# A change to a kernel

A Trainium2 kernel in Tile. Each change is traced through the code before it is run; then its result is given, and at the end why.

## The inputs

From the reference program:

~~~python
kernel_name = 'mk_conv_preact_d1_conv_nchw128_9bf02f'
def setup_inputs(seed: int = 0):
    np.random.seed(seed)
    _w = jnp.asarray
    def _rec_inputs():
        import jax
        import jax.numpy as jnp
        _gk = jax.random.key(seed)
        x = -0.000296 + 1 * jax.random.normal(jax.random.fold_in(_gk, 1), (160, 128, 32, 32), jnp.float32)
        return x
    x = _rec_inputs()
    def _L0_conv_setup():
        import jax, jax.numpy as jnp
        import numpy as np
        N = 5
        IN_CH = 128
        OUT_CH = 128
        K = 3
        STRIDE = 1
        PAD = 1
        RES_DENOS = (3.0, 5.0)
        def _ste_floor(v):
            return v + jax.lax.stop_gradient(jnp.floor(v) - v)
        key = jax.random.key(seed)
        kx, ku = jax.random.split(key)
        D = IN_CH * OUT_CH * K * K
        x = jax.random.normal(kx, (160, IN_CH, 32, 32), dtype=jnp.float32)
        U = jax.random.normal(ku, (N, D), dtype=jnp.float32) * jnp.sqrt(2.0 / D).astype(jnp.float32)
        return {'x': x, 'U': U}
    _L0_conv_all = _L0_conv_setup()
    _L0_conv_in = {k: v for k, v in _L0_conv_all.items() if k in ('U', )}
    del _L0_conv_all
    return {
        "x": x,
        "L0_conv_U": _L0_conv_in["U"],
    }
~~~

## The kernel

This version passes the check below.

~~~python
from contextlib import ExitStack
import concourse.bass as bass
import concourse.tile as tile
from concourse import bass_isa, mybir
from concourse._compat import with_exitstack
from concourse.masks import make_identity
F32 = mybir.dt.float32
I32 = mybir.dt.int32
MM = mybir.dt.float16
ALU = mybir.AluOpType
AX = mybir.AxisListType
PSUM = bass.MemoryType.PSUM
N_SETS = 5
GROUP = 4
TAPS = 9
EPS = 1e-5
NB = 4
SCALE = 512.0
WIDEST = 128.0
ROUND = 12582912.0
class Steps:
    def __init__(self, nc, pool, us):
        self.nc = nc
        P = nc.NUM_PARTITIONS
        def col(tag, dt=F32):
            return pool.tile([P, 1], dt, tag=tag, name=tag)
        ext = pool.tile([P, 2, N_SETS], F32, tag="ext", name="ext")
        for n in range(N_SETS):
            nc.vector.tensor_reduce(ext[:, 0, n : n + 1], us[n], AX.X, ALU.max)
            nc.vector.tensor_reduce(ext[:, 1, n : n + 1], us[n], AX.X, ALU.min, negate=True)
        ext1 = pool.tile([P, 2], F32, tag="ext1", name="ext1")
        nc.vector.tensor_reduce(ext1, ext, AX.X, ALU.max)
        extg = pool.tile([P, 2], F32, tag="extg", name="extg")
        nc.gpsimd.partition_all_reduce(extg, ext1, P, bass_isa.ReduceOp.max)
        def divide_exact(tag, a, m):
            q0, rem, q1 = col(tag + "q0"), col(tag + "rem"), col(tag)
            nc.vector.tensor_scalar_mul(q0, a, 1.0 / m)
            nc.vector.scalar_tensor_tensor(rem, q0, -(m - 1.0), a, ALU.mult, ALU.add)
            nc.vector.tensor_sub(rem, rem, q0)
            nc.vector.scalar_tensor_tensor(q1, rem, 1.0 / m, q0, ALU.mult, ALU.add)
            return q1
        def parts(tag, s):
            r, nr, hi, lo = col(tag + "r"), col(tag + "nr"), col(tag + "hi"), col(tag + "lo")
            nc.vector.reciprocal(r, s)
            nc.vector.tensor_scalar_mul(nr, r, -1.0)
            nc.vector.tensor_single_scalar(
                hi.bitcast(I32), s.bitcast(I32), -4096, op=ALU.bitwise_and
            )
            nc.vector.tensor_sub(lo, s, hi)
            return r, nr, hi, lo
        span = col("span")
        nc.vector.tensor_add(span, extg[:, 0:1], extg[:, 1:2])
        self.s1 = divide_exact("s1", span, 3.0)
        self.s2 = divide_exact("s2", self.s1, 5.0)
        self.parts1 = parts("s1", self.s1)
        self.parts2 = parts("s2", self.s2)
        self.s2z = col("s2z")
        nc.vector.tensor_scalar_mul(self.s2z, self.s2, 1.0 / SCALE)
        big, far = col("big"), col("far")
        self.far = col("fari", I32)
        nc.vector.tensor_reduce(big, extg, AX.X, ALU.max)
        nc.vector.scalar_tensor_tensor(far, span, WIDEST, big, ALU.mult, ALU.is_lt)
        nc.vector.tensor_copy(self.far, far)
    def floor_div(self, k, v, n, t, parts):
        nc = self.nc
        r, nr, hi, lo = parts
        nc.vector.tensor_scalar(n, v, r, ROUND, ALU.mult, ALU.add)
        nc.vector.tensor_scalar_add(n, n, -ROUND)
        nc.vector.scalar_tensor_tensor(t, n, hi, v, ALU.mult, ALU.subtract)
        nc.vector.scalar_tensor_tensor(t, n, lo, t, ALU.mult, ALU.add)
        nc.vector.scalar_tensor_tensor(t, t, nr, n, ALU.mult, ALU.add)
        nc.vector.tensor_tensor(t, t, n, ALU.is_lt)
        nc.vector.tensor_sub(k, n, t)
    def quantise(self, pool, un, n):
        nc = self.nc
        FW = un.shape[1]
        nn, tt, k1, k2, v1 = (
            pool.tile([nc.NUM_PARTITIONS, FW], F32, tag=tag, name=f"{tag}_{n}")
            for tag in ("nn", "tt", "k1", "k2", "v1")
        )
        self.floor_div(k1, un, nn, tt, self.parts1)
        nc.vector.tensor_scalar_mul(v1, k1, self.s1)
        nc.vector.tensor_sub(un, un, v1)
        self.floor_div(k2, un, nn, tt, self.parts2)
        return k1, k2, v1
def group_mean_matrix(nc, pool):
    P = nc.NUM_PARTITIONS
    gavg = pool.tile([P, P // GROUP, GROUP], F32, tag="gavg", name="gavg")
    nc.gpsimd.memset(gavg, 1.0 / GROUP)
    nc.gpsimd.affine_select(
        out=gavg, in_=gavg, compare_op=ALU.is_ge, fill=0.0, base=0,
        pattern=[[-GROUP, P // GROUP], [0, GROUP]], channel_multiplier=1,
    )
    nc.gpsimd.affine_select(
        out=gavg, in_=gavg, compare_op=ALU.is_ge, fill=0.0, base=GROUP - 1,
        pattern=[[GROUP, P // GROUP], [0, GROUP]], channel_multiplier=-1,
    )
    return gavg.rearrange("p g k -> p (g k)")
def group_statistics(nc, small, psum, gavg, mhalf, images, scale, name):
    P = nc.NUM_PARTITIONS
    nb = len(images)
    half = images[0].shape[1] // 2
    mv = small.tile([P, nb, 2], F32, tag="mv", name=f"mv{name}")
    for j, image in enumerate(images):
        st = small.tile([P, 2, 6], F32, tag="st", name=f"st{name}_{j}")
        for h in range(2):
            nc.vector.bn_stats(st[:, h, :], image[:, h * half : (h + 1) * half])
        nc.vector.bn_aggr(mv[:, j, :], st)
    pg = psum.tile([P, 2, nb], F32, tag="pg", name=f"pg{name}")
    nc.tensor.matmul(pg[:, 0, :], gavg, mv[:, :, 0], start=True, stop=True)
    gm = small.tile([P, nb], F32, tag="gm", name=f"gm{name}")
    nc.vector.tensor_copy(gm, pg[:, 0, :])
    dv = small.tile([P, nb], F32, tag="dv", name=f"dv{name}")
    nc.vector.tensor_sub(dv, mv[:, :, 0], gm)
    nc.vector.tensor_mul(dv, dv, dv)
    nc.vector.tensor_add(dv, dv, mv[:, :, 1])
    nc.tensor.matmul(pg[:, 1, :], gavg, dv, start=True, stop=True)
    ve = small.tile([P, nb], F32, tag="ve", name=f"ve{name}")
    nc.vector.tensor_scalar_add(ve, pg[:, 1, :], EPS)
    rstd = small.tile([P, nb], F32, tag="rstd", name=f"rstd{name}")
    nc.gpsimd.tensor_tensor(rstd, ve, mhalf, ALU.pow)
    if scale != 1.0:
        nc.vector.tensor_scalar_mul(rstd, rstd, scale)
    return gm, rstd
def general_path(tc, keep, steps, x, u, out):
    nc = tc.nc
    IMGS, C, H, W = x.shape
    P = nc.NUM_PARTITIONS
    FW = C * TAPS
    xv = x.rearrange("(b n) c h w -> n c b (h w)", n=N_SETS)
    ov = out.rearrange("(b n) c h w -> n c b (h w)", n=N_SETS)
    uv = u.rearrange("n (o f) -> n o f", o=C)
    far = nc.values_load(steps.far[0:1, 0:1], min_val=0, max_val=1)
    with tc.If(far > 0), ExitStack() as ctx:
        one = ctx.enter_context(tc.tile_pool(name="g_one", bufs=1))
        psum = ctx.enter_context(tc.tile_pool(name="g_psum", bufs=1, space=PSUM))
        ident = one.tile([P, P], F32, tag="ident", name="g_ident")
        make_identity(nc, ident)
        gavg = group_mean_matrix(nc, one)
        mhalf = one.tile([P, 1], F32, tag="mhalf", name="g_mhalf")
        nc.gpsimd.memset(mhalf, -0.5)
        pad = one.tile([P, H + 2, W + 2], F32, tag="pad", name="g_pad")
        nc.gpsimd.memset(pad, 0.0)
        for n in range(N_SETS):
            un = one.tile([P, FW], F32, tag="u", name=f"g_u{n}")
            nc.sync.dma_start(un, uv[n])
            k1, k2, v1 = steps.quantise(one, un, f"g{n}")
            nc.vector.scalar_tensor_tensor(k2, k2, steps.s2, v1, ALU.mult, ALU.add)
            wt = one.tile([P, TAPS, C], F32, tag="wt", name=f"g_wt{n}")
            w3 = k2.rearrange("o (i k) -> o i k", k=TAPS)
            for k in range(TAPS):
                pt = psum.tile([P, C], F32, tag="pt", name=f"g_pt{n}_{k}")
                nc.tensor.transpose(pt, w3[:, :, k], ident)
                nc.scalar.copy(wt[:, k, :], pt)
            with tc.For_i(0, IMGS // N_SETS, 1) as b:
                xt = one.tile([P, H * W], F32, tag="xt", name=f"g_xt{n}")
                nc.sync.dma_start(xt, xv[n, :, bass.ds(b, 1), :])
                gm, rstd = group_statistics(
                    nc, one, psum, gavg, mhalf, [xt], 1.0, f"g{n}"
                )
                nc.vector.tensor_scalar(
                    pad[:, 1 : H + 1, 1 : W + 1],
                    xt.rearrange("p (h w) -> p h w", w=W),
                    gm, rstd, ALU.subtract, ALU.mult,
                )
                pc = psum.tile([P, 2, H * W // 2], F32, tag="pc", name=f"g_pc{n}")
                for tap in range(TAPS):
                    kh, kw = divmod(tap, 3)
                    for h in range(2):
                        r0 = h * (H // 2) + kh
                        nc.tensor.matmul(
                            pc[:, h, :].rearrange("p (h w) -> p h w", w=W),
                            wt[:, tap, :],
                            pad[:, r0 : r0 + H // 2, kw : kw + W],
                            start=(tap == 0),
                            stop=(tap == TAPS - 1),
                        )
                xh = xt.rearrange("p (h f) -> p h f", h=2)
                nc.vector.tensor_add(xh, xh, pc)
                nc.sync.dma_start(ov[n, :, bass.ds(b, 1), :], xt)
def main_path(tc, keep, x, u, out):
    nc = tc.nc
    IMGS, C, H, W = x.shape
    P = nc.NUM_PARTITIONS
    assert C == P and H * W == 1024
    PIX = H * W
    HALF = PIX // 2
    HROWS = H // 2
    FW = C * TAPS
    n_chunks = IMGS // (N_SETS * NB)
    xv = x.rearrange("(b n) c h w -> n c b (h w)", n=N_SETS)
    ov = out.rearrange("(b n) c h w -> n c b (h w)", n=N_SETS)
    uv = u.rearrange("n (o f) -> n o f", o=C)
    ctx = ExitStack()
    const = ctx.enter_context(tc.tile_pool(name="const", bufs=1))
    qpool = ctx.enter_context(tc.tile_pool(name="quant", bufs=1))
    xpool = ctx.enter_context(tc.tile_pool(name="x", bufs=4))
    zpool = ctx.enter_context(tc.tile_pool(name="z", bufs=2))
    small = ctx.enter_context(tc.tile_pool(name="small", bufs=3))
    ps_conv = ctx.enter_context(tc.tile_pool(name="ps_conv", bufs=3, space=PSUM))
    ps_stat = ctx.enter_context(tc.tile_pool(name="ps_stat", bufs=1, space=PSUM))
    ps_tr = ctx.enter_context(tc.tile_pool(name="ps_tr", bufs=1, space=PSUM))
    us = []
    for n in range(N_SETS):
        un = const.tile([P, FW], F32, tag=f"u{n}", name=f"u{n}")
        nc.scalar.dma_start(un, uv[n])
        us.append(un)
    ident = const.tile([P, P], F32, tag="ident", name="ident")
    make_identity(nc, ident)
    gavg = group_mean_matrix(nc, const)
    mhalf = const.tile([P, NB], F32, tag="mhalf", name="mhalf")
    nc.gpsimd.memset(mhalf, -0.5)
    parts_pool = ctx.enter_context(tc.tile_pool(name="parts", bufs=6))
    steps = Steps(nc, keep, us)
    def make_weights(n):
        k1, k2, _ = steps.quantise(qpool, us[n], n)
        nc.vector.scalar_tensor_tensor(k2, k1, 5.0, k2, ALU.mult, ALU.add)
        wt = const.tile([P, TAPS, C], MM, tag=f"wt{n}", name=f"wt{n}")
        k3 = k2.rearrange("o (i k) -> o i k", k=TAPS)
        for t0 in range(0, TAPS, 4):
            cnt = min(4, TAPS - t0)
            pt = ps_tr.tile([P, 4, C], F32, tag="pt", name=f"pt{n}_{t0}")
            for k in range(cnt):
                nc.tensor.transpose(pt[:, k, :], k3[:, :, t0 + k], ident)
            nc.scalar.copy(wt[:, t0 : t0 + cnt, :], pt[:, :cnt, :])
        return wt
    def load(g):
        n, c = divmod(g, n_chunks)
        xt = xpool.tile([P, NB, PIX], F32, tag="xt", name=f"xt{g}")
        nc.sync.dma_start(xt, xv[n, :, c * NB : (c + 1) * NB, :])
        return xt
    def statistics(g, xt):
        images = [xt[:, j, :] for j in range(NB)]
        return group_statistics(nc, small, ps_stat, gavg, mhalf, images, SCALE, g)
    def split(g, j, xt, gm, rstd):
        z = zpool.tile([P, PIX], F32, tag="z", name=f"z{g}_{j}")
        nc.vector.tensor_scalar(
            z, xt[:, j, :], gm[:, j : j + 1], rstd[:, j : j + 1], ALU.subtract, ALU.mult
        )
        hi = parts_pool.tile([P, H, W], MM, tag="hi", name=f"hi{g}_{j}")
        lo = parts_pool.tile([P, H, W], MM, tag="lo", name=f"lo{g}_{j}")
        hi_flat, lo_flat = (t.rearrange("p h w -> p (h w)") for t in (hi, lo))
        nc.scalar.copy(hi_flat, z)
        nc.vector.tensor_sub(lo_flat, z, hi_flat)
        return hi, lo
    tap_order = [4, 0, 1, 2, 3, 5, 6, 7, 8]
    def conv(g, j, xt, wt, pair):
        pc = ps_conv.tile([P, 2, HALF], F32, tag="pc", name=f"pc{g}_{j}")
        for tap in tap_order:
            dh, dw = tap // 3 - 1, tap % 3 - 1
            c0, c1 = max(0, -dw), W - max(0, dw)
            for part in range(2):
                for h in range(2):
                    r0 = max(h * HROWS, -dh)
                    r1 = min((h + 1) * HROWS, H - dh)
                    nc.tensor.matmul(
                        pc[:, h, :].rearrange("p (h w) -> p h w", w=W)[
                            :, r0 - h * HROWS : r1 - h * HROWS, c0:c1
                        ],
                        wt[:, tap, :],
                        pair[part][:, r0 + dh : r1 + dh, c0 + dw : c1 + dw],
                        start=(tap == tap_order[0] and part == 0),
                        stop=(tap == tap_order[-1] and part == 1),
                    )
        xj = xt[:, j, :].rearrange("p (h f) -> p h f", h=2)
        nc.vector.scalar_tensor_tensor(xj, pc, steps.s2z, xj, ALU.mult, ALU.add)
    total = N_SETS * n_chunks
    ahead = 3
    xts = {g: load(g) for g in range(min(ahead, total))}
    wts = {0: make_weights(0)}
    norm = statistics(0, xts[0])
    pairs = [split(0, j, xts[0], *norm) for j in range(2)]
    for g in range(total):
        n, c = divmod(g, n_chunks)
        xt = xts.pop(g)
        for j in range(NB):
            if j == 1 and g + 1 < total:
                norm_next = statistics(g + 1, xts[g + 1])
            if j < 2:
                pairs.append(split(g, j + 2, xt, *norm))
            elif g + 1 < total:
                pairs.append(split(g + 1, j - 2, xts[g + 1], *norm_next))
            conv(g, j, xt, wts[n], pairs.pop(0))
            if j == 0 and g + ahead < total:
                xts[g + ahead] = load(g + ahead)
            if j == 2 and c == 1 and n + 1 < N_SETS:
                wts[n + 1] = make_weights(n + 1)
        if g + 1 < total:
            norm = norm_next
        nc.scalar.dma_start(ov[n, :, c * NB : (c + 1) * NB, :], xt)
    ctx.close()
    return steps
@with_exitstack
def preact_conv_kernel(
    ctx: ExitStack,
    tc: tile.TileContext,
    x: bass.AP,
    u: bass.AP,
    out: bass.AP,
):
    keep = ctx.enter_context(tc.tile_pool(name="keep", bufs=1))
    steps = main_path(tc, keep, x, u, out)
    general_path(tc, keep, steps, x, u, out)
_INS = ["x", "L0_conv_U"]
_OUTS = [((160, 128, 32, 32), "float32")]
def kernel(**inputs):
    import numpy as _np
    import concourse.bacc as _bacc
    import concourse.tile as _tile
    from concourse import mybir as _mybir
    from concourse.bass_utils import run_bass_kernel_spmd as _run
    nc = _bacc.Bacc("TRN2", target_bir_lowering=False, num_devices=1)
    arrays, args = {}, []
    for name in _INS:
        a = _np.ascontiguousarray(inputs[name])
        arrays[f"in_{name}_dram"] = a
        args.append(nc.dram_tensor(f"in_{name}_dram", a.shape, _mybir.dt.from_np(a.dtype), kind="ExternalInput").ap())
    for i, (shape, dtype) in enumerate(_OUTS):
        dt = _mybir.dt.from_np(_np.dtype(dtype))
        args.append(nc.dram_tensor(f"out_{i}_dram", shape, dt, kind="ExternalOutput").ap())
    with _tile.TileContext(nc) as tc:
        preact_conv_kernel(tc, *args)
    r = _run(nc, [arrays], core_ids=[0])
    got = tuple(r.results[0][f"out_{i}_dram"] for i in range(len(_OUTS)))
    return got[0]
~~~

## The check

Each version is built for the chip and then run in the instruction-level simulator with its race detector on. The run must end, and the outputs must be finite and agree with the reference within bounds. A version can fail by a data race, a semaphore race, a deadlock, NaN or inf, wrong values, a read of memory that it has not written, or a refusal by the build. The simulator fills memory that was never written with NaN and refuses most reads of bytes that still belong to an earlier tile. Tile gives a tile its slot at its first write; tiles of one tag take their slots in the order in which the code first writes them, while other ready work may be reordered; a deadlock over slots is found when the kernel is built. The race detector takes semaphore waits and drains, with what follows from them, as order. Queue order serves between TensorE's matmuls and transposes, except in the row-tile case below; on another engine it does not order a compute instruction's write after an earlier compute instruction's read, whatever the distance. It also counts as data races, when nothing orders them, two engines on one PSUM bank and 32-partition quadrant, reads included; two matmuls from different row tiles of one tiling mode into one bank and quadrant; and two Pool instructions in which different Q7 cores both read or both write the same 16 partitions, the cores being counted from each operand's start partition. A wait on an engine's compute instruction covers its earlier compute instructions. Most reads of SBUF or PSUM bytes last written under another tensor's name are refused, padding included.

## Change 1, to the kernel above

~~~diff
--- before.py
+++ after.py
@@ -1,37 +1,35 @@
 from contextlib import ExitStack
 import concourse.bass as bass
 import concourse.tile as tile
-from concourse import bass_isa, mybir
+from concourse import mybir
 from concourse._compat import with_exitstack
 from concourse.masks import make_identity
 F32 = mybir.dt.float32
 I32 = mybir.dt.int32
 MM = mybir.dt.float16
 ALU = mybir.AluOpType
+ACTF = mybir.ActivationFunctionType
 AX = mybir.AxisListType
 PSUM = bass.MemoryType.PSUM
 N_SETS = 5
 GROUP = 4
 TAPS = 9
+ROW = 3
 EPS = 1e-5
 NB = 4
 SCALE = 512.0
 WIDEST = 128.0
 ROUND = 12582912.0
 class Steps:
-    def __init__(self, nc, pool, us):
+    def __init__(self, nc, pool):
         self.nc = nc
-        P = nc.NUM_PARTITIONS
-        def col(tag, dt=F32):
-            return pool.tile([P, 1], dt, tag=tag, name=tag)
-        ext = pool.tile([P, 2, N_SETS], F32, tag="ext", name="ext")
-        for n in range(N_SETS):
-            nc.vector.tensor_reduce(ext[:, 0, n : n + 1], us[n], AX.X, ALU.max)
-            nc.vector.tensor_reduce(ext[:, 1, n : n + 1], us[n], AX.X, ALU.min, negate=True)
-        ext1 = pool.tile([P, 2], F32, tag="ext1", name="ext1")
-        nc.vector.tensor_reduce(ext1, ext, AX.X, ALU.max)
-        extg = pool.tile([P, 2], F32, tag="extg", name="extg")
-        nc.gpsimd.partition_all_reduce(extg, ext1, P, bass_isa.ReduceOp.max)
+        self.pool = pool
+        self.s2z = self.col("s2z")
+        self.far = self.col("fari", I32)
+    def col(self, tag, dt=F32):
+        return self.pool.tile([self.nc.NUM_PARTITIONS, 1], dt, tag=tag, name=tag)
+    def from_range(self, extg):
+        nc, col = self.nc, self.col
         def divide_exact(tag, a, m):
             q0, rem, q1 = col(tag + "q0"), col(tag + "rem"), col(tag)
             nc.vector.tensor_scalar_mul(q0, a, 1.0 / m)
@@ -51,38 +49,38 @@
         span = col("span")
         nc.vector.tensor_add(span, extg[:, 0:1], extg[:, 1:2])
         self.s1 = divide_exact("s1", span, 3.0)
+        self.parts1 = parts("s1", self.s1)
         self.s2 = divide_exact("s2", self.s1, 5.0)
-        self.parts1 = parts("s1", self.s1)
         self.parts2 = parts("s2", self.s2)
-        self.s2z = col("s2z")
         nc.vector.tensor_scalar_mul(self.s2z, self.s2, 1.0 / SCALE)
         big, far = col("big"), col("far")
-        self.far = col("fari", I32)
         nc.vector.tensor_reduce(big, extg, AX.X, ALU.max)
         nc.vector.scalar_tensor_tensor(far, span, WIDEST, big, ALU.mult, ALU.is_lt)
         nc.vector.tensor_copy(self.far, far)
     def floor_div(self, k, v, n, t, parts):
         nc = self.nc
         r, nr, hi, lo = parts
-        nc.vector.tensor_scalar(n, v, r, ROUND, ALU.mult, ALU.add)
-        nc.vector.tensor_scalar_add(n, n, -ROUND)
-        nc.vector.scalar_tensor_tensor(t, n, hi, v, ALU.mult, ALU.subtract)
-        nc.vector.scalar_tensor_tensor(t, n, lo, t, ALU.mult, ALU.add)
-        nc.vector.scalar_tensor_tensor(t, t, nr, n, ALU.mult, ALU.add)
-        nc.vector.tensor_tensor(t, t, n, ALU.is_lt)
-        nc.vector.tensor_sub(k, n, t)
-    def quantise(self, pool, un, n):
+        yield nc.vector.tensor_scalar(n, v, r, ROUND, ALU.mult, ALU.add)
+        yield nc.vector.tensor_scalar_add(n, n, -ROUND)
+        yield nc.vector.scalar_tensor_tensor(t, n, hi, v, ALU.mult, ALU.subtract)
+        yield nc.vector.scalar_tensor_tensor(t, n, lo, t, ALU.mult, ALU.add)
+        yield nc.vector.scalar_tensor_tensor(t, t, nr, n, ALU.mult, ALU.add)
+        yield nc.vector.tensor_tensor(t, t, n, ALU.is_lt)
+        yield nc.vector.tensor_sub(k, n, t)
+    def quantise(self, pool, un, name, combine):
         nc = self.nc
-        FW = un.shape[1]
-        nn, tt, k1, k2, v1 = (
-            pool.tile([nc.NUM_PARTITIONS, FW], F32, tag=tag, name=f"{tag}_{n}")
-            for tag in ("nn", "tt", "k1", "k2", "v1")
-        )
-        self.floor_div(k1, un, nn, tt, self.parts1)
-        nc.vector.tensor_scalar_mul(v1, k1, self.s1)
-        nc.vector.tensor_sub(un, un, v1)
-        self.floor_div(k2, un, nn, tt, self.parts2)
-        return k1, k2, v1
+        nn, tt, k1, k2, v1, rest = (
+            pool.tile(list(un.shape), F32, tag=tag, name=f"{tag}_{name}")
+            for tag in ("nn", "tt", "k1", "k2", "v1", "rest")
+        )
+        yield from self.floor_div(k1, un, nn, tt, self.parts1)
+        yield nc.vector.tensor_scalar_mul(v1, k1, self.s1)
+        yield nc.vector.tensor_sub(rest, un, v1)
+        yield from self.floor_div(k2, rest, nn, tt, self.parts2)
+        yield combine(k1, k2, v1)
+def run(steps):
+    for _ in steps:
+        pass
 def group_mean_matrix(nc, pool):
     P = nc.NUM_PARTITIONS
     gavg = pool.tile([P, P // GROUP, GROUP], F32, tag="gavg", name="gavg")
@@ -96,40 +94,55 @@
         pattern=[[GROUP, P // GROUP], [0, GROUP]], channel_multiplier=-1,
     )
     return gavg.rearrange("p g k -> p (g k)")
-def group_statistics(nc, small, psum, gavg, mhalf, images, scale, name):
-    P = nc.NUM_PARTITIONS
-    nb = len(images)
-    half = images[0].shape[1] // 2
-    mv = small.tile([P, nb, 2], F32, tag="mv", name=f"mv{name}")
-    for j, image in enumerate(images):
-        st = small.tile([P, 2, 6], F32, tag="st", name=f"st{name}_{j}")
+class Statistics:
+    def __init__(self, nc, small, psum, gavg, mhalf, nb, scale, name):
+        self.nc, self.small, self.psum, self.gavg, self.mhalf = nc, small, psum, gavg, mhalf
+        self.nb, self.scale, self.name = nb, scale, name
+        self.mv = self.tile("mv", [nb, 2])
+    def tile(self, tag, shape):
+        return self.small.tile(
+            [self.nc.NUM_PARTITIONS, *shape], F32, tag=tag, name=f"{tag}{self.name}"
+        )
+    def image(self, j, image):
+        half = image.shape[1] // 2
+        st = self.small.tile(
+            [self.nc.NUM_PARTITIONS, 2, 6], F32, tag="st", name=f"st{self.name}_{j}"
+        )
         for h in range(2):
-            nc.vector.bn_stats(st[:, h, :], image[:, h * half : (h + 1) * half])
-        nc.vector.bn_aggr(mv[:, j, :], st)
-    pg = psum.tile([P, 2, nb], F32, tag="pg", name=f"pg{name}")
-    nc.tensor.matmul(pg[:, 0, :], gavg, mv[:, :, 0], start=True, stop=True)
-    gm = small.tile([P, nb], F32, tag="gm", name=f"gm{name}")
-    nc.vector.tensor_copy(gm, pg[:, 0, :])
-    dv = small.tile([P, nb], F32, tag="dv", name=f"dv{name}")
-    nc.vector.tensor_sub(dv, mv[:, :, 0], gm)
-    nc.vector.tensor_mul(dv, dv, dv)
-    nc.vector.tensor_add(dv, dv, mv[:, :, 1])
-    nc.tensor.matmul(pg[:, 1, :], gavg, dv, start=True, stop=True)
-    ve = small.tile([P, nb], F32, tag="ve", name=f"ve{name}")
-    nc.vector.tensor_scalar_add(ve, pg[:, 1, :], EPS)
-    rstd = small.tile([P, nb], F32, tag="rstd", name=f"rstd{name}")
-    nc.gpsimd.tensor_tensor(rstd, ve, mhalf, ALU.pow)
-    if scale != 1.0:
-        nc.vector.tensor_scalar_mul(rstd, rstd, scale)
-    return gm, rstd
+            self.nc.vector.bn_stats(st[:, h, :], image[:, h * half : (h + 1) * half])
+        self.nc.vector.bn_aggr(self.mv[:, j, :], st)
+    def means(self):
+        self.pg = self.psum.tile(
+            [self.nc.NUM_PARTITIONS, 2, self.nb], F32, tag="pg", name=f"pg{self.name}"
+        )
+        self.nc.tensor.matmul(
+            self.pg[:, 0, :], self.gavg, self.mv[:, :, 0], start=True, stop=True
+        )
+    def deviations(self):
+        nc, mv = self.nc, self.mv
+        self.gm = self.tile("gm", [self.nb])
+        nc.vector.tensor_copy(self.gm, self.pg[:, 0, :])
+        self.dv = self.tile("dv", [self.nb])
+        nc.vector.tensor_sub(self.dv, mv[:, :, 0], self.gm)
+        nc.vector.tensor_mul(self.dv, self.dv, self.dv)
+        nc.vector.tensor_add(self.dv, self.dv, mv[:, :, 1])
+    def variances(self):
+        self.nc.tensor.matmul(self.pg[:, 1, :], self.gavg, self.dv, start=True, stop=True)
+    def scales(self):
+        nc = self.nc
+        ve = self.tile("ve", [self.nb])
+        nc.vector.tensor_scalar_add(ve, self.pg[:, 1, :], EPS)
+        self.rstd = self.tile("rstd", [self.nb])
+        nc.gpsimd.tensor_tensor(self.rstd, ve, self.mhalf[:, : self.nb], ALU.pow)
+        if self.scale != 1.0:
+            nc.gpsimd.tensor_scalar_mul(self.rstd, self.rstd, self.scale)
 def general_path(tc, keep, steps, x, u, out):
     nc = tc.nc
     IMGS, C, H, W = x.shape
     P = nc.NUM_PARTITIONS
-    FW = C * TAPS
     xv = x.rearrange("(b n) c h w -> n c b (h w)", n=N_SETS)
     ov = out.rearrange("(b n) c h w -> n c b (h w)", n=N_SETS)
-    uv = u.rearrange("n (o f) -> n o f", o=C)
+    uv = u.rearrange("n (o i k) -> n o i k", o=C, k=TAPS)
     far = nc.values_load(steps.far[0:1, 0:1], min_val=0, max_val=1)
     with tc.If(far > 0), ExitStack() as ctx:
         one = ctx.enter_context(tc.tile_pool(name="g_one", bufs=1))
@@ -142,26 +155,32 @@
         pad = one.tile([P, H + 2, W + 2], F32, tag="pad", name="g_pad")
         nc.gpsimd.memset(pad, 0.0)
         for n in range(N_SETS):
-            un = one.tile([P, FW], F32, tag="u", name=f"g_u{n}")
+            un = one.tile([P, C, TAPS], F32, tag="u", name=f"g_u{n}")
             nc.sync.dma_start(un, uv[n])
-            k1, k2, v1 = steps.quantise(one, un, f"g{n}")
-            nc.vector.scalar_tensor_tensor(k2, k2, steps.s2, v1, ALU.mult, ALU.add)
+            wn = one.tile([P, C, TAPS], F32, tag="w", name=f"g_w{n}")
+            def combine(k1, k2, v1, wn=wn):
+                return nc.vector.scalar_tensor_tensor(
+                    wn, k2, steps.s2, v1, ALU.mult, ALU.add
+                )
+            run(steps.quantise(one, un, f"g{n}", combine))
             wt = one.tile([P, TAPS, C], F32, tag="wt", name=f"g_wt{n}")
-            w3 = k2.rearrange("o (i k) -> o i k", k=TAPS)
             for k in range(TAPS):
                 pt = psum.tile([P, C], F32, tag="pt", name=f"g_pt{n}_{k}")
-                nc.tensor.transpose(pt, w3[:, :, k], ident)
+                nc.tensor.transpose(pt, wn[:, :, k], ident)
                 nc.scalar.copy(wt[:, k, :], pt)
             with tc.For_i(0, IMGS // N_SETS, 1) as b:
                 xt = one.tile([P, H * W], F32, tag="xt", name=f"g_xt{n}")
                 nc.sync.dma_start(xt, xv[n, :, bass.ds(b, 1), :])
-                gm, rstd = group_statistics(
-                    nc, one, psum, gavg, mhalf, [xt], 1.0, f"g{n}"
-                )
+                stats = Statistics(nc, one, psum, gavg, mhalf, 1, 1.0, f"g{n}")
+                stats.image(0, xt)
+                stats.means()
+                stats.deviations()
+                stats.variances()
+                stats.scales()
                 nc.vector.tensor_scalar(
                     pad[:, 1 : H + 1, 1 : W + 1],
                     xt.rearrange("p (h w) -> p h w", w=W),
-                    gm, rstd, ALU.subtract, ALU.mult,
+                    stats.gm, stats.rstd, ALU.subtract, ALU.mult,
                 )
                 pc = psum.tile([P, 2, H * W // 2], F32, tag="pc", name=f"g_pc{n}")
                 for tap in range(TAPS):
@@ -178,118 +197,274 @@
                 xh = xt.rearrange("p (h f) -> p h f", h=2)
                 nc.vector.tensor_add(xh, xh, pc)
                 nc.sync.dma_start(ov[n, :, bass.ds(b, 1), :], xt)
-def main_path(tc, keep, x, u, out):
-    nc = tc.nc
-    IMGS, C, H, W = x.shape
-    P = nc.NUM_PARTITIONS
-    assert C == P and H * W == 1024
-    PIX = H * W
-    HALF = PIX // 2
-    HROWS = H // 2
-    FW = C * TAPS
-    n_chunks = IMGS // (N_SETS * NB)
-    xv = x.rearrange("(b n) c h w -> n c b (h w)", n=N_SETS)
-    ov = out.rearrange("(b n) c h w -> n c b (h w)", n=N_SETS)
-    uv = u.rearrange("n (o f) -> n o f", o=C)
-    ctx = ExitStack()
-    const = ctx.enter_context(tc.tile_pool(name="const", bufs=1))
-    qpool = ctx.enter_context(tc.tile_pool(name="quant", bufs=1))
-    xpool = ctx.enter_context(tc.tile_pool(name="x", bufs=4))
-    zpool = ctx.enter_context(tc.tile_pool(name="z", bufs=2))
-    small = ctx.enter_context(tc.tile_pool(name="small", bufs=3))
-    ps_conv = ctx.enter_context(tc.tile_pool(name="ps_conv", bufs=3, space=PSUM))
-    ps_stat = ctx.enter_context(tc.tile_pool(name="ps_stat", bufs=1, space=PSUM))
-    ps_tr = ctx.enter_context(tc.tile_pool(name="ps_tr", bufs=1, space=PSUM))
-    us = []
-    for n in range(N_SETS):
-        un = const.tile([P, FW], F32, tag=f"u{n}", name=f"u{n}")
-        nc.scalar.dma_start(un, uv[n])
-        us.append(un)
-    ident = const.tile([P, P], F32, tag="ident", name="ident")
-    make_identity(nc, ident)
-    gavg = group_mean_matrix(nc, const)
-    mhalf = const.tile([P, NB], F32, tag="mhalf", name="mhalf")
-    nc.gpsimd.memset(mhalf, -0.5)
-    parts_pool = ctx.enter_context(tc.tile_pool(name="parts", bufs=6))
-    steps = Steps(nc, keep, us)
-    def make_weights(n):
-        k1, k2, _ = steps.quantise(qpool, us[n], n)
-        nc.vector.scalar_tensor_tensor(k2, k1, 5.0, k2, ALU.mult, ALU.add)
-        wt = const.tile([P, TAPS, C], MM, tag=f"wt{n}", name=f"wt{n}")
-        k3 = k2.rearrange("o (i k) -> o i k", k=TAPS)
-        for t0 in range(0, TAPS, 4):
-            cnt = min(4, TAPS - t0)
-            pt = ps_tr.tile([P, 4, C], F32, tag="pt", name=f"pt{n}_{t0}")
-            for k in range(cnt):
-                nc.tensor.transpose(pt[:, k, :], k3[:, :, t0 + k], ident)
-            nc.scalar.copy(wt[:, t0 : t0 + cnt, :], pt[:, :cnt, :])
-        return wt
-    def load(g):
-        n, c = divmod(g, n_chunks)
-        xt = xpool.tile([P, NB, PIX], F32, tag="xt", name=f"xt{g}")
-        nc.sync.dma_start(xt, xv[n, :, c * NB : (c + 1) * NB, :])
-        return xt
-    def statistics(g, xt):
-        images = [xt[:, j, :] for j in range(NB)]
-        return group_statistics(nc, small, ps_stat, gavg, mhalf, images, SCALE, g)
-    def split(g, j, xt, gm, rstd):
-        z = zpool.tile([P, PIX], F32, tag="z", name=f"z{g}_{j}")
+class Main:
+    LEAD = 2
+    STAT_LEAD = 12
+    LOAD_LEAD = 16
+    FIRST = 3
+    ROWS = ((4, 3, 5), (1, 0, 2), (7, 6, 8))
+    def __init__(self, tc, ctx, keep, x, u, out):
+        nc = self.nc = tc.nc
+        self.imgs, C, self.H, self.W = x.shape
+        P = self.P = nc.NUM_PARTITIONS
+        assert C == P and self.H * self.W == 1024
+        self.per_set = self.imgs // N_SETS
+        self.xv = x.rearrange("(b n) c h w -> n c b (h w)", n=N_SETS)
+        self.ov = out.rearrange("(b n) c h w -> n c b (h w)", n=N_SETS)
+        self.uv = u.rearrange("n (o i k) -> n o i k", o=C, k=TAPS)
+        def pool(name, bufs, **kw):
+            return ctx.enter_context(tc.tile_pool(name=name, bufs=bufs, **kw))
+        self.const = pool("const", 1)
+        self.qpool = pool("quant", 2)
+        self.xpool = pool("x", 7)
+        self.zpool = pool("z", 3)
+        self.parts = pool("parts", 6)
+        self.small = pool("small", 3)
+        self.st_small = pool("st_small", 4)
+        self.ps_conv = pool("ps_conv", 3, space=PSUM)
+        self.ps_stat = pool("ps_stat", 1, space=PSUM)
+        self.ps_tr = pool("ps_tr", 1, space=PSUM)
+        self.steps = Steps(nc, keep)
+        self.chunks, self.pairs, self.pcs, self.wts = {}, {}, {}, {}
+        cuts = [0, 2, 4, 8, 12, *range(16, self.imgs + 1, 8)]
+        self.groups = [range(a, b) for a, b in zip(cuts, cuts[1:])]
+        self.group_of = {i: k for k, g in enumerate(self.groups) for i in g}
+        self.stats = {}
+    def place(self, i):
+        return divmod(i, self.per_set)
+    def load(self, c, single=False):
+        xt = self.xpool.tile([self.P, NB, 1024], F32, tag="xt", name=f"xt{c}")
+        self.chunks[c] = xt
+        n, b = self.place(c * NB)
+        if not single:
+            self.nc.sync.dma_start(xt, self.xv[n, :, b : b + NB, :])
+            return
+        for j in range(NB):
+            self.nc.sync.dma_start(xt[:, j, :], self.xv[n, :, b + j, :])
+    def image(self, i):
+        return self.chunks[i // NB][:, i % NB, :]
+    def weight_range(self, us):
+        nc, P = self.nc, self.P
+        ext = self.const.tile([P, 2, N_SETS], F32, tag="ext", name="ext")
+        for n in range(N_SETS):
+            nc.vector.tensor_reduce(ext[:, 0, n : n + 1], us[n], AX.XY, ALU.max)
+            nc.vector.tensor_reduce(
+                ext[:, 1, n : n + 1], us[n], AX.XY, ALU.min, negate=True
+            )
+        ext1 = self.const.tile([P, 2], F32, tag="ext1", name="ext1")
+        nc.vector.tensor_reduce(ext1, ext, AX.X, ALU.max)
+        return ext1
+    def over_partitions(self, ext1, ident):
+        nc, P = self.nc, self.P
+        rows = self.ps_tr.tile([1, 2, P], F32, tag="pt", name="rows")
+        for k in range(2):
+            nc.tensor.transpose(rows[:, k, :], ext1[:, k : k + 1], ident)
+        yield
+        top = self.const.tile([1, 2], F32, tag="top", name="top")
+        nc.vector.tensor_reduce(top, rows, AX.X, ALU.max)
+        ones = self.const.tile([1, P], F32, tag="ones", name="ones")
+        nc.vector.memset(ones, 1.0)
+        spread = self.ps_tr.tile([P, 2], F32, tag="pt", name="spread")
+        nc.tensor.matmul(spread, ones, top, start=True, stop=True)
+        yield
+        extg = self.const.tile([P, 2], F32, tag="extg", name="extg")
+        nc.vector.tensor_copy(extg, spread)
+        self.steps.from_range(extg)
+    def make_row(self, n, row):
+        nc, P = self.nc, self.P
+        m = self.qpool.tile([P, P, ROW], MM, tag="m", name=f"m{n}_{row}")
+        def combine(k1, k2, v1):
+            return nc.vector.scalar_tensor_tensor(m, k1, 5.0, k2, ALU.mult, ALU.add)
+        un = self.us[n][:, :, ROW * row : ROW * row + ROW]
+        yield from self.steps.quantise(self.qpool, un, f"{n}_{row}", combine)
+        pt = self.ps_tr.tile([P, ROW, P], MM, tag="pt", name=f"pt{n}_{row}")
+        for k in range(ROW):
+            nc.tensor.transpose(pt[:, k, :], m[:, :, k], self.ident)
+        wt = self.const.tile([P, ROW, P], MM, tag=f"wt{n}_{row}", name=f"wt{n}_{row}")
+        nc.scalar.copy(wt, pt)
+        self.wts[n, row] = wt
+    def measure(self, i):
+        k = self.group_of[i]
+        g = self.groups[k]
+        if i == g.start:
+            self.stats[k] = Statistics(
+                self.nc, self.small, self.ps_stat, self.gavg, self.mhalf, len(g), SCALE, k
+            )
+        self.stats[k].image(i - g.start, self.image(i))
+    def normalise(self, i):
+        nc = self.nc
+        st = self.stats[self.group_of[i]]
+        j = i - self.groups[self.group_of[i]].start
+        z = self.zpool.tile([self.P, 1024], F32, tag="z", name=f"z{i}")
         nc.vector.tensor_scalar(
-            z, xt[:, j, :], gm[:, j : j + 1], rstd[:, j : j + 1], ALU.subtract, ALU.mult
-        )
-        hi = parts_pool.tile([P, H, W], MM, tag="hi", name=f"hi{g}_{j}")
-        lo = parts_pool.tile([P, H, W], MM, tag="lo", name=f"lo{g}_{j}")
+            z, self.image(i), st.gm[:, j : j + 1], st.rstd[:, j : j + 1],
+            ALU.subtract, ALU.mult,
+        )
+        hi, lo = (
+            self.parts.tile([self.P, self.H, self.W], MM, tag=t, name=f"{t}{i}")
+            for t in ("hi", "lo")
+        )
+        nc.scalar.copy(hi.rearrange("p h w -> p (h w)"), z)
+        self.pairs[i] = (hi, lo, z)
+    def remainder(self, i):
+        hi, lo, z = self.pairs[i]
         hi_flat, lo_flat = (t.rearrange("p h w -> p (h w)") for t in (hi, lo))
-        nc.scalar.copy(hi_flat, z)
-        nc.vector.tensor_sub(lo_flat, z, hi_flat)
-        return hi, lo
-    tap_order = [4, 0, 1, 2, 3, 5, 6, 7, 8]
-    def conv(g, j, xt, wt, pair):
-        pc = ps_conv.tile([P, 2, HALF], F32, tag="pc", name=f"pc{g}_{j}")
-        for tap in tap_order:
+        self.nc.vector.tensor_sub(lo_flat, z, hi_flat)
+    def conv(self, i, row, halves=(0, 1)):
+        nc, H, W = self.nc, self.H, self.W
+        n, _ = self.place(i)
+        if i not in self.pcs:
+            self.pcs[i] = self.ps_conv.tile([self.P, 2, 512], F32, tag="pc", name=f"pc{i}")
+        pc = self.pcs[i].rearrange("p a (h w) -> p a h w", w=W)
+        first, final = self.ROWS[0][0], self.ROWS[-1][-1]
+        for tap in self.ROWS[row]:
             dh, dw = tap // 3 - 1, tap % 3 - 1
             c0, c1 = max(0, -dw), W - max(0, dw)
             for part in range(2):
+                for h in halves:
+                    top = h * (H // 2)
+                    r0, r1 = max(top, -dh), min(top + H // 2, H - dh)
+                    nc.tensor.matmul(
+                        pc[:, h, r0 - top : r1 - top, c0:c1],
+                        self.wts[n, tap // ROW][:, tap % ROW, :],
+                        self.pairs[i][part][:, r0 + dh : r1 + dh, c0 + dw : c1 + dw],
+                        start=(tap == first and part == 0),
+                        stop=(tap == final and part == 1),
+                    )
+    def residual(self, i):
+        pc = self.pcs.pop(i)
+        del self.pairs[i]
+        n, b = self.place(i)
+        xj = self.image(i).rearrange("p (h f) -> p h f", h=2)
+        halves = [slice(0, 1), slice(1, 2)] if i == self.imgs - 1 else [slice(0, 2)]
+        for h in halves:
+            self.nc.vector.scalar_tensor_tensor(
+                xj[:, h], pc[:, h], self.steps.s2z, xj[:, h], ALU.mult, ALU.add
+            )
+            if i >= self.imgs - NB:
+                to = self.ov[n, :, b, :].rearrange("p (h f) -> p h f", h=2)
+                self.nc.scalar.dma_start(to[:, h], xj[:, h])
+        if i < self.imgs - NB and i % NB == NB - 1:
+            self.nc.scalar.dma_start(
+                self.ov[n, :, b - NB + 1 : b + 1, :], self.chunks[i // NB]
+            )
+    def run(self):
+        nc, P = self.nc, self.P
+        self.us = []
+        for n in range(N_SETS):
+            un = self.const.tile([P, P, TAPS], F32, tag=f"u{n}", name=f"u{n}")
+            (nc.sync, nc.scalar)[n % 2].dma_start(un, self.uv[n])
+            self.us.append(un)
+        self.load(0, single=True)
+        self.load(1)
+        self.load(2)
+        warm = self.const.tile([P, 1], F32, tag="warm", name="warm")
+        nc.vector.memset(warm, 0.0)
+        nc.scalar.copy(warm, warm)
+        ident = self.const.tile([P, P], F32, tag="ident", name="ident")
+        make_identity(nc, ident)
+        self.ident = self.const.tile([P, P], MM, tag="ident16", name="ident16")
+        nc.gpsimd.tensor_copy(self.ident, ident)
+        self.gavg = group_mean_matrix(nc, self.const)
+        self.mhalf = self.const.tile([P, 8], F32, tag="mhalf", name="mhalf")
+        nc.gpsimd.memset(self.mhalf, -0.5)
+        ext1 = self.weight_range(self.us)
+        over = self.over_partitions(ext1, ident)
+        next(over)
+        self.measure(0)
+        next(over)
+        self.measure(1)
+        self.stats[0].means()
+        run(over)
+        row = self.make_row(0, 1)
+        def take(steps, count):
+            for _ in range(count):
+                next(steps, None)
+        take(row, 2)
+        self.stats[0].deviations()
+        self.stats[0].variances()
+        take(row, 2)
+        self.stats[0].scales()
+        take(row, 6)
+        self.normalise(0)
+        take(row, 2)
+        self.normalise(1)
+        run(row)
+        self.remainder(0)
+        self.remainder(1)
+        self.conv(0, 0)
+        self.conv(1, 0)
+        row = self.make_row(0, 0)
+        self.measure(2)
+        self.measure(3)
+        self.stats[1].means()
+        take(row, 2)
+        self.stats[1].deviations()
+        self.stats[1].variances()
+        take(row, 4)
+        self.stats[1].scales()
+        take(row, 4)
+        self.normalise(2)
+        take(row, 3)
+        self.remainder(2)
+        run(row)
+        self.conv(2, 0)
+        for i in range(self.FIRST):
+            self.conv(i, 1)
+        row = self.make_row(0, 2)
+        take(row, 8)
+        self.normalise(3)
+        take(row, 3)
+        self.remainder(3)
+        run(row)
+        for i in range(4, 8):
+            self.measure(i)
+        ready, measured, loaded, later = [self.stats[2]], 8, 3, None
+        middle = []
+        for i in range(self.imgs):
+            n, b = self.place(i)
+            final = i == self.imgs - 1
+            for st in ready:
+                st.means()
+            for st in middle:
+                st.variances()
+            if self.FIRST + 1 <= i + self.LEAD < self.imgs:
+                self.normalise(i + self.LEAD)
+            if i < self.FIRST:
+                self.conv(i, 2)
+            elif not final:
+                for r in range(len(self.ROWS)):
+                    self.conv(i, r)
+            else:
                 for h in range(2):
-                    r0 = max(h * HROWS, -dh)
-                    r1 = min((h + 1) * HROWS, H - dh)
-                    nc.tensor.matmul(
-                        pc[:, h, :].rearrange("p (h w) -> p h w", w=W)[
-                            :, r0 - h * HROWS : r1 - h * HROWS, c0:c1
-                        ],
-                        wt[:, tap, :],
-                        pair[part][:, r0 + dh : r1 + dh, c0 + dw : c1 + dw],
-                        start=(tap == tap_order[0] and part == 0),
-                        stop=(tap == tap_order[-1] and part == 1),
-                    )
-        xj = xt[:, j, :].rearrange("p (h f) -> p h f", h=2)
-        nc.vector.scalar_tensor_tensor(xj, pc, steps.s2z, xj, ALU.mult, ALU.add)
-    total = N_SETS * n_chunks
-    ahead = 3
-    xts = {g: load(g) for g in range(min(ahead, total))}
-    wts = {0: make_weights(0)}
-    norm = statistics(0, xts[0])
-    pairs = [split(0, j, xts[0], *norm) for j in range(2)]
-    for g in range(total):
-        n, c = divmod(g, n_chunks)
-        xt = xts.pop(g)
-        for j in range(NB):
-            if j == 1 and g + 1 < total:
-                norm_next = statistics(g + 1, xts[g + 1])
-            if j < 2:
-                pairs.append(split(g, j + 2, xt, *norm))
-            elif g + 1 < total:
-                pairs.append(split(g + 1, j - 2, xts[g + 1], *norm_next))
-            conv(g, j, xt, wts[n], pairs.pop(0))
-            if j == 0 and g + ahead < total:
-                xts[g + ahead] = load(g + ahead)
-            if j == 2 and c == 1 and n + 1 < N_SETS:
-                wts[n + 1] = make_weights(n + 1)
-        if g + 1 < total:
-            norm = norm_next
-        nc.scalar.dma_start(ov[n, :, c * NB : (c + 1) * NB, :], xt)
-    ctx.close()
-    return steps
+                    for r in range(len(self.ROWS)):
+                        self.conv(i, r, (h,))
+            if i > 0:
+                self.residual(i - 1)
+            if self.FIRST + 1 <= i + self.LEAD < self.imgs:
+                self.remainder(i + self.LEAD)
+            for st in middle:
+                st.scales()
+            for st in ready:
+                st.deviations()
+            middle, ready = ready, []
+            ahead = i + 9 if i < 8 else min(2 * i + 2, i + self.STAT_LEAD + 1)
+            while measured < min(self.imgs, ahead):
+                self.measure(measured)
+                k = self.group_of[measured]
+                measured += 1
+                if measured == self.groups[k].stop:
+                    ready.append(self.stats[k])
+            if b == self.per_set * 3 // 8 and n + 1 < N_SETS:
+                later = (s for row in (1, 0, 2) for s in self.make_row(n + 1, row))
+            if later is not None:
+                take(later, 4)
+                if b == self.per_set - 1:
+                    run(later)
+            while loaded * NB < min(self.imgs, i + self.LOAD_LEAD):
+                self.load(loaded)
+                loaded += 1
+        self.residual(self.imgs - 1)
 @with_exitstack
 def preact_conv_kernel(
     ctx: ExitStack,
@@ -299,8 +474,10 @@
     out: bass.AP,
 ):
     keep = ctx.enter_context(tc.tile_pool(name="keep", bufs=1))
-    steps = main_path(tc, keep, x, u, out)
-    general_path(tc, keep, steps, x, u, out)
+    with ExitStack() as main_ctx, tc.manual_schedule():
+        main = Main(tc, main_ctx, keep, x, u, out)
+        main.run()
+    general_path(tc, keep, main.steps, x, u, out)
 _INS = ["x", "L0_conv_U"]
 _OUTS = [((160, 128, 32, 32), "float32")]
 def kernel(**inputs):
~~~

### Trace

**Step 1. The hunks.**
- Imports: `bass_isa` goes; `ROW = 3` is added.
- `Steps`: the range search moves out, and `from_range(extg)` fills the `keep` columns.
- `floor_div` and `quantise` become generators, with a new tag `rest` and a `combine` callback.
- `Statistics` is split into phases; the scale multiply moves to GpSimd.
- `general_path`: `un` and `wn` are [128,128,9].
- `Main`: pools `quant` 2, `x` 7, `z` 3, `parts` 6, `small` 3. PSUM tag `pt` holds `rows`, `spread` and fp16 transposes. Weights are made per row of three taps. There is a hand-ordered prologue and a loop over 160 images.
- The entry wraps `Main` in `tc.manual_schedule()`, whose source is not printed.

**Step 2. Does SBUF hold it?** Bytes per partition, each tile padded to 32:
- `const`: u 5×4608 = 23040, wt 15×768 = 11520, ident 512, ident16 256, gavg 512, ones 512, ext 64, five small tiles 160; total 36576.
- `quant`: 2×(6×1536+768) = 19968.
- `x`: 7×16384 = 114688.
- `z`: 3×4096 = 12288.
- `parts`: 6×2×2048 = 24576.
- `small`: 3×(64+64+4×32) = 768.
- `keep`: 19×32 = 608. `st_small` gets no tile.

The sum is 209472. The Trainium skill, "SBUF — State Buffer", gives about 208 KiB usable after the descriptor scratch, which is 212992. The margin is about 3,400 bytes.

**Step 3. PSUM banks.** `pc` takes 3×2 banks, `pg` one and `pt` one: 8 of 8. `rows` is 1024 B, `spread` 8 B and the fp16 `pt` 768 B, each inside one bank.

**Step 4. Range over partitions.** `ext` is filled on all ten columns by `AX.XY` reduces. Two transposes of `ext1[:, k : k + 1]` write both halves of `rows`. `tensor_reduce(top, rows, AX.X, ALU.max)` gives [1,2]. `spread` takes the single `pt` slot after that read and is written whole with `start=True`, contracting over one partition, so each value is 1.0 times `top`. Whether that fp32 product is bit-exact, the Trainium skill does not say; a last-bit change in `span` would move only weights that sit on a step edge. `run(over)` comes before `make_row(0, 1)` is first advanced, so `parts1` and `parts2` exist when needed.

**Step 5. Weights.** With `s1` = span/3, `k1` lies in about −2..1 and `k2` in 0..4, so `5*k1 + k2` is a small integer, exact in fp16. `rest` holds `un - v1`, and `us` stays intact for the other rows. Can an fp16 transpose write PSUM? The Trainium skill, "PSUM — Partial Sum Buffer", says transposes write the input dtype uncast, and that 2-byte outputs land correctly for unit step, even runs and 4-byte starts. `pt[:, k, :]` has 128 elements at byte 256k, which meets all three. All three slices are written before `nc.scalar.copy(wt, pt)`. `wts[n, tap // ROW][:, tap % ROW, :]` is tap 3·row+k, the slice that `un` took.

**Step 6. Is each row made before its use?** `ROWS[0]` = (4,3,5) needs row 1, which is run out before `conv(0, 0)`. `ROWS[1]` needs row 0, run out before `conv(i, 1)`. Row 2 is finished before the loop. For later sets each row yields 7+2+7+1 = 17 times, 51 in all. `take(later, 4)` from b = 12 makes its 52nd call at b = 24, which emits the last transposes. The generator reads `n` lazily, and `n` is constant over b = 12..31, so the set index is right.

**Step 7. Accumulation.** `first` = 4 has dh = dw = 0, so `start` at part 0 writes all 512 columns of each half's bank. `final` = 8 carries `stop`. Images 0, 1 and 2 are open together but in separate `pc` slots. `pc3` is first written at i = 3, after `residual(0)` at i = 1 released a slot. For image 159 each half runs rows 0..2 alone, again starting at tap 4.

**Step 8. Statistics timing.** The groups are [0,2), [2,4), [4,8), [8,12), [12,16), [16,24) and onward by 8.
- Group 2: means and deviations at i = 0, variances and scales at i = 1, `normalise(4)` at i = 2.
- Group 3: complete at i = 3 (`ahead` 12), scales at 5, `normalise(8)` at 6.
- Group 4: complete at 7, scales at 9, `normalise(12)` at 10.
- Group 5: `ahead` = min(24, 24) at i = 11, scales at 13, `normalise(16)` at 14.
- Steady state, stop s: complete at s−13, scales at s−11, first normalise at s−10. For s = 160 these are 147, 149 and 150.

From group 2 on, every `rstd` is written one trip ahead of its first reader. The one `pg` slot is last read in `scales` before the next `means`. `mv` is written on all `len(g)` columns before `means`, and `mhalf` is 8 wide for nb ≤ 8.

**Step 9. Loads and slots.** Chunk c loads at the end of trip 4c−15. Trip i measures at most image i+12, while from trip 1 on images below i+15 were already loaded. Chunk 3 loads at i = 0 and image 12 is measured at i = 4. Slot reuse: chunk c−7 is stored in `residual(4c−25)`, at trip 4c−24, nine trips before the load. `z` is released by `remainder` in the same trip; the prologue holds two at most. `hi` and `lo` hold at most images 0..3 against 6 slots. `gm` and `rstd` of group k+3 are written long after group k's last normalise. Each release precedes its reuse in the written order, so no slot cycle forms.

**Step 10. Neighbours on engines.** On GpSimd, `pow` and then `tensor_scalar_mul` on `rstd` both start at partition 0, so each core touches only its own 16 partitions; both operands are in SBUF. The same holds for the `ident` copy to fp16. `warm` is memset before the ScalarE copy reads it. In `residual(159)`, `pc[:, 0]` and `pc[:, 1]` are different banks, so a VectorE read of half 0 cannot collide with TensorE writing half 1. `image(i)` is measured and normalised before `residual(i)` overwrites it, a dependency on one tile.

**Step 11. Stores.** For i%4 = 3 and i < 156, `ov[n, :, b-3 : b+1]` matches the slice `load` read, since 32 divides by 4. Images 156..158 go out whole and 159 by halves. All 160 images are covered once.

**Step 12. General path.** `wn` is written whole by `combine` before its transposes. `far` compares 128·span < big; span exceeds big here, so it is 0 and the block is only built.

**Step 13. Weighing.** No step reached a failure. What remains possible is a build refusal, from the margin of about 3,400 bytes or from the unprinted `manual_schedule`. The riskiest new access is `normalise(i + self.LEAD)` reading `st.rstd` with one trip of slack; it is closed by `ahead = ... min(2 * i + 2, i + self.STAT_LEAD + 1)`. The version is expected to pass.

Verdict before the run: it passes the check (chance of passing: 72 in 100).

### Result

The version passed the check. It also gave the right result on a Trainium2 chip.

## Why change 1 passed

A near version was refused by the build:

~~~text
ValueError: Not enough space for pool "ps_tr" with 2 kb per partition, max_allocated=0 in MemoryType.PSUM. There was 0 banks left
  Pool allocated at kernel.py:216
  line 499, in kernel: preact_conv_kernel(tc, *args)
~~~

From that version to this one:

~~~diff
--- before.py
+++ after.py
@@ -257,5 +257,5 @@
     def over_partitions(self, ext1, ident):
         nc, P = self.nc, self.P
-        rows = self.ps_stat.tile([1, 2, P], F32, tag="rows", name="rows")
+        rows = self.ps_tr.tile([1, 2, P], F32, tag="pt", name="rows")
         for k in range(2):
             nc.tensor.transpose(rows[:, k, :], ext1[:, k : k + 1], ident)
@@ -265,5 +265,5 @@
         ones = self.const.tile([1, P], F32, tag="ones", name="ones")
         nc.vector.memset(ones, 1.0)
-        spread = self.ps_stat.tile([P, 2], F32, tag="rows", name="spread")
+        spread = self.ps_tr.tile([P, 2], F32, tag="pt", name="spread")
         nc.tensor.matmul(spread, ones, top, start=True, stop=True)
         yield
~~~

The tightest place is the PSUM bank budget. The Trainium skill, "PSUM — Partial Sum Buffer", gives 8 banks of 2 KiB per partition. In Tile each tag of a pool owns `bufs` slots, and a PSUM slot is padded to a bank. `ps_conv` holds 3 slots of [128, 2, 512] fp32, 4096 B or 2 banks each: 6 banks. Tag `pg` in `ps_stat` takes 1 and tag `pt` in `ps_tr` takes 1, which makes 8.

The change adds two PSUM tiles, and both reuse the existing tag: `rows = self.ps_tr.tile([1, 2, P], F32, tag="pt", name="rows")` and the same for `spread`. Sharing one slot forms no cycle: `tensor_reduce(top, rows, ...)` is the last read of `rows` and feeds the matmul into `spread`, and `tensor_copy(extg, spread)` feeds `from_range`, on which the first fp16 `pt` depends.

The near version put both tiles in `ps_stat` under a second tag, `rows`. That pool then needs 2 banks, 6 + 2 = 8, and `ps_tr`, opened last, would be the ninth. The message says this: "ps_tr" asks for 2 kb with "0 banks left".

The trace in hindsight. The forecast was right. Step 3 decided it, counting 6 + 1 + 1 = 8 banks with `rows`, `spread` and the fp16 tiles all under `pt`; step 4 closed the reuse of that slot. Step 13 ranked the `rstd` timing and the SBUF margin as the main risks and omitted the bank count, which had no spare. The result settles the build doubts over the margin of about 3,400 bytes and over `manual_schedule`, whose lines were left out. The step 4 doubt over exact fp32 products is settled only to the check's bounds, on the chip too; bit-exactness was not run.

To carry over. When a change adds a PSUM tile to a Tile kernel, count banks per pool as the sum over its tags of `bufs` times banks per slot, however small the tile. If the total is already 8, check that the new tile reuses an existing tag and that the earlier tile's last read comes before the new first write.
